# A change to a kernel

A Trainium2 kernel in raw Bass. Each change is traced through the code before it is run; then its result is given, and at the end why.

## The inputs

The reference program's inputs, by name, type and shape:

~~~text
x: float32 [3125, 64]
src: int32 [100000]
dst: int32 [100000]
edge_attr_64: float32 [100000, 64]
edge_type_16: int32 [100000]
edge_type_32: int32 [100000]
edge_weight: float32 [100000]
edge_weight1: float32 [100000, 1]
L0_gnn_W: float32 [64, 64]
L0_gnn_b: float32 [64]
L1_gnn_W: float32 [64, 64]
L1_gnn_b: float32 [64]
L1_gnn_eps: float32 []
L2_gnn_basis: float32 [30, 64, 64]
L2_gnn_coeff: float32 [32, 30]
L2_gnn_self_weight: float32 [64, 64]
L2_gnn_bias: float32 [64]
L3_gnn_weight: float32 [16, 64, 64]
~~~

## The kernel

This version passes the check below. Parts that the changes do not touch are left out, as marked.

~~~python
import concourse.bass as bass
from concourse import mybir
from contextlib import ExitStack
def gnn_stack(nc, x, src, dst, edge_attr, etype16, etype32, weight0, weight3,
              W0, b0, W1, b1, eps1, basis, coeff, self_w, b2, W3, out):
    fp32, bf16, i32, fp16 = mybir.dt.float32, mybir.dt.bfloat16, mybir.dt.int32, mybir.dt.float16
    ALU, ACT, AX = mybir.AluOpType, mybir.ActivationFunctionType, mybir.AxisListType
    P = 128
    N, D = x.shape
    E = src.shape[0]
    R2, NB = coeff.shape
    R3 = W3.shape[0]
    HALF = P // 2
    SLOTS = -(-E // P)
# ... lines 15 to 17 left out
    C = 23
    PAIRS = SLOTS // (2 * C)
    assert PAIRS * 2 * C == SLOTS
    COLS = -(-N // P)
    NPAD = COLS * P
    LASTROWS = N - (COLS - 1) * P
    G = 5
    NG = COLS // G
    GW = G * D
    HC = 2 * COLS
    HCH = COLS
    LN_EPS = 1e-5
# ... lines 30 to 38 stand in the diff
    INEXACT = dict(allow_small_or_imprecise_dtypes=True)
# ... lines 40 to 55 stand in the diff
    table0 = dram("table0", [NPAD, D])
    table1 = dram("table1", [NPAD, D])
    table2 = dram("table2", [NPAD * R2, D])
    table3 = dram("table3", [NPAD * R3, D])
# ... lines 60 to 64 left out
    def halves(vec):
# ... lines 66 to 70 left out
    with ctx:
        def sb(name, shape, dt=fp32):
            return ctx.enter_context(nc.sbuf_tensor(name, shape, dt))
        def sem(name):
            return ctx.enter_context(nc.semaphore(name))
        src_i = sb("src_i", [P, SLOTS + 2 * C], i32)
        dst_i = sb("dst_i", [P, SLOTS], i32)
        rows2 = sb("rows2", [P, SLOTS + 2 * C], i32)
        rows3 = sb("rows3", [P, SLOTS + 2 * C], i32)
        key_i = sb("key_i", [P, SLOTS], i32)
        src_lo, src_hi, dst_lo, dst_hi = (sb(n, [P, SLOTS], bf16) for n in ("src_lo", "src_hi", "dst_lo", "dst_hi"))
        edge_w = sb("edge_w", [P, SLOTS])
# ... lines 83 to 98 stand in the diff
        upper = sb("upper", [P, P])
        ones = sb("ones", [P, P])
        zero_b = sb("zero_b", [P, HALF], bf16)
        feats = sb("feats", [P, COLS, D])
        side = sb("side", [P, COLS, D])
        aggT = sb("aggT", [D, G * P])
        part_hm = sb("part_hm", [P, G, 2 * D], bf16)
# ... lines 106 to 112 stand in the diff
        tail_sum = sb("tail_sum", [P, D])
        carry_hot = sb("carry_hot", [P, NPAD])
        next_i = sb("next_i", [P, 1], i32)
        last_dst, goes_on, eps_sb, eps1p = (sb(n, [P, 1]) for n in ("last_dst", "goes_on", "eps_sb", "eps1p"))
        (deg_out, out_sqrt, out_scale, deg_in, has_in, in_clip, in_sqrt, in_scale, in_inv, col_tot, col_cum,
         end_f, end_up) = (sb(n, [P, COLS]) for n in (
# ... lines 119 to 134 left out
        rel2, rel3, self3 = ([sb(f"{n}_{part}", [P, w], bf16) for part in ("h", "m", "x")]
# ... lines 136 to 141 left out
        hot_src = [in_ytile(0, bf16), in_ytile(1, bf16),
                   ends_sum[:, :, :].rearrange("p c f -> p (c f)").bitcast(bf16).rearrange("p (c e) -> p c e", e=P)]
        ramp_src = in_ytile(2, fp16)
        psA = ctx.enter_context(nc.psum_tensor("psA", [P, 4 * BANK], fp32))
        psB = ctx.enter_context(nc.psum_tensor("psB", [P, 4 * BANK], fp32))
        keep = psB[:, 0:KF * C].rearrange("p (f t) -> p f t", t=C)
        weights = psA[:, 0:SLOTS]
        attr_ps = psA[:, 0:C * D]
# ... lines 150 to 155 stand in the diff
        tot_ps = psA[:, 2 * BANK + D:2 * BANK + D + COLS]
        carry_ps = psB[:, 0:COLS * D]
        turn_ps = psA[0:D, 2 * BANK:2 * BANK + G * P]
        turn_parts = psA[:, 2 * BANK:2 * BANK + G * P].bitcast(bf16).rearrange("p (k n) -> p k n", k=2)
        def lin_ps(q):
            return psA[:, (q % 2) * BANK:(q % 2) * BANK + GW]
        def y_ps(h):
            return psB[:, (h % 2) * 2 * BANK:(h % 2 + 1) * 2 * BANK]
        def over_cols(v, n):
            return v.unsqueeze(2).broadcast_to([P, n, D])
        def cube(t):
            return t.rearrange("p (c f) -> p c f", f=D)
# ... lines 168 to 171 left out
        s_pool = sem("ramps_made")
# ... lines 173 to 192 left out
        s_zero = sem("keep_zeroed")
# ... lines 194 to 199 stand in the diff
        s_rep = sem("nodes_replicated")
# ... lines 201 to 223 left out
        s_wparts = sem("weight_parts_ready")
        s_wt = sem("weights_multiplied")
        s_wc = sem("weights_copied")
        s_y = sem("table_product")
        s_yc = sem("table_copied")
        s_yst = [sem(f"wide_table_stored{y}") for y in range(Y)]
        s_out = sem("output_stored")
        s_go = sem("chunk_started")
        LAYER_ROWS = [src_i, src_i, rows2, rows3]
# ... lines 233 to 256 stand in the diff
        @block.sync
        def _(sp):
            sp.wait_ge(s_init, INITS)
            for n, h in enumerate(halves(src)):
                sp.dma_start(src_i[n * HALF:(n + 1) * HALF, 0:SLOTS], h).then_inc(s_src, 16)
            sp.dma_start(feats[:, 0:COLS - 1, :], by_col(x[0:(COLS - 1) * P, :])).then_inc(s_x, 16)
            sp.dma_start(feats[0:LASTROWS, COLS - 1, :], x[(COLS - 1) * P:N, :]).then_inc(s_x, 16)
            for n, h in enumerate(halves(dst)):
                sp.dma_start(dst_i[n * HALF:(n + 1) * HALF, :], h).then_inc(s_dst, 16)
            after = dst[SLOTS:SLOTS + E_HALF].rearrange("(p t) -> p t", t=SLOTS)
            sp.dma_start(next_i[0:HALF, :], after[:, 0:1], allow_slow_non_contiguous=True).then_inc(s_dst, 16)
            after = dst[HI0 + SLOTS:E].rearrange("(p t) -> p t", t=SLOTS)
            sp.dma_start(next_i[HALF:P - 1, :], after[:, 0:1], allow_slow_non_contiguous=True).then_inc(s_dst, 16)
# ... lines 270 to 277 left out
            def store_sums(layer):
# ... lines 279 to 282 left out
                def body(trip, last=False):
                    for b in range(2):
                        sp.wait_ge(s_run[b], layer * PAIRS + 1 + trip)
                        sp.dma_start(sums_pt[:, bass.ds(trip * (2 * C * D) + b * C * D, C * D)],
                                     run[b][:, :]).then_inc(s_wr[b], 16)
                        if layer == 1 and not last:
                            load_attr(b, trip * (2 * C * D) + (2 + b) * C * D)
# ... lines 290 to 295 left out
            def store_table(layer):
# ... lines 297 to 303 left out
                rel, before = WIDE[layer]
                wide = tables[layer].rearrange("(n r) f -> n (r f)", r=rel)
                for c in range(COLS):
                    sp.wait_ge(s_yc, halves_before(layer, c + 1))
                    y = (before + c) % Y
                    sp.dma_start(wide[c * P:(c + 1) * P, :], ytiles[:, y, 0:rel * D]).then_inc(s_yst[y], 16)
# ... lines 310 to 316 left out
            sp.dma_start(by_col(out[0:(COLS - 1) * P, :]), feats[:, 0:COLS - 1, :]).then_inc(s_out, 16)
            sp.dma_start(out[(COLS - 1) * P:N, :], feats[0:LASTROWS, COLS - 1, :]).then_inc(s_out, 16)
            sp.wait_ge(s_out, 32)
        @block.gpsimd
        def _(pool):
# ... lines 322 to 332 stand in the diff
            steps = [0]
# ... lines 334 to 337 left out
            def weight_parts(w, value):
                cols = value.shape[1]
                low, high = slice(0, D), slice(D, P)
                rest = run[0]
                for at in range(0, cols, 2 * BANK):
# ... lines 343 to 347 left out
                    link(nc.gpsimd.tensor_tensor(x[low], rest[low, 0:n], m[low], ALU.subtract))
# ... lines 349 to 351 left out
            weight_parts(rel3, rel3_sb[:, :])
# ... lines 353 to 360 stand in the diff
                else:
                    for y in range(Y):
                        pool.wait_ge(s_yst[y], 16 * stored(WIDE[layer][1] + COLS, y))
                def body(trip):
                    for b in range(2):
                        pool.wait_ge(s_idx[b], layer * (PAIRS + 1) + 1 + trip)
# ... lines 367 to 378 stand in the diff
                pool.wait_ge(s_endi, 1)
# ... lines 380 to 382 left out
                for c in range(COLS):
# ... lines 384 to 386 left out
                    ).then_inc(s_end[c // G], 16)
# ... lines 388 to 391 left out
        def _(act):
# ... lines 393 to 400 left out
            for h in range(2):
                half = slice(h * D, (h + 1) * D)
# ... lines 403 to 416 left out
            def spread(layer, trip, b):
                if b or not first(layer, trip):
                    act.wait_ge(s_scan[1 - b], layer * PAIRS + trip + b)
                nc.scalar.copy(keep[:, :, 1:C],
                               same[:, bass.ds(trip * (2 * C) + b * C + 1, C - 1)]
                               .unsqueeze(1).broadcast_to([P, KF, C - 1])).then_inc(s_keep, 1)
            def chunks(layer):
                act.wait_ge(s_zero, layer + 1)
                if layer in (0, 3):
                    act.wait_ge(s_w, 32 if layer == 0 else 64)
# ... lines 427 to 436 stand in the diff
                        next_chunk = (trip, 1) if b == 0 else (trip + 1, 0)
                        if b and isinstance(trip, int) and trip == PAIRS - 1:
                            next_chunk = None
                        if layer == 1:
                            if isinstance(trip, int) and trip == 0 and b == 0:
                                stage_attr(trip, b)
                                spread(layer, trip, b)
                            act.wait_ge(s_used[b], n + 1)
                            nc.scalar.activation(msgT[b][:, :, :], msgT[b][:, :, :], ACT.Relu)\
                                .then_inc(s_moved[b], 1)
                            if next_chunk:
                                stage_attr(*next_chunk)
# ... lines 449 to 458 stand in the diff
                        nc.scalar.copy(run[b][:, :].rearrange("p (t f) -> p f t", f=D),
# ... lines 460 to 466 stand in the diff
                    nc.scalar.activation(in_sqrt[:, :], in_clip[:, :], ACT.Sqrt).then_inc(s_sqrt, 1)
# ... lines 468 to 472 left out
                if layer != 1:
                    nc.scalar.copy(side[:, :, :].rearrange("p c f -> p (c f)"), carry_ps).then_inc(s_csum, 1)
                def turned(g):
                    q = layer * NG + g
                    act.wait_ge(s_xt, q - NG + 1)
                    for k, t in enumerate((hmT, hlT)):
                        nc.scalar.copy(t[:, g * G * P:(g + 1) * G * P], turn_parts[:, k, :]).then_inc(s_xT, 1)
                def table(c):
                    rel, before = WIDE[layer + 1]
# ... lines 482 to 524 left out
        def _(pe):
            def count(base, trip, b):
                pe.wait_ge(s_hot[b], 2 * (base + trip) + 2)
                for s in range(C):
                    last = nc.tensor.matmul(hist, hot_lo[b][:, :, s], hot_hi[b][:, :, s],
# ... lines 530 to 535 left out
            def pick(layer, trip, b):
                n = pick_number(layer, trip, b)
                start = isinstance(n, int) and n == 0
                def replicate(trip, b):
                    for i in range(PICKS):
                        slot = bass.ds(trip * (2 * C) + (b + 1) * C - PICKS + i, 1)
                        last = nc.tensor.transpose(node_rows[:, i, :], src_c[:, slot].broadcast_to([P, P]),
                                                   ident_h[:, :])
                    last.then_inc(s_rep, 1)
                if isinstance(trip, int) and trip == 0:
                    if not start:
                        pe.wait_ge(s_sel, PICKS * n)
                    replicate(trip, b)
                for j in range(NPP):
                    if j >= 2 or not start:
# ... lines 551 to 564 stand in the diff
                                        skip_group_check=True)
                if not start:
                    last.then_inc(s_cnt64, 1)
            def spread_degrees(n):
                pe.wait_ge(s_deg64, n)
                for h in range(2):
                    last = nc.tensor.matmul(deg_ps[h * HALF:(h + 1) * HALF, :], ident[0:HALF, 0:HALF],
                                            deg64[:, h * HCH:(h + 1) * HCH], start=True, stop=True)
                last.then_inc(s_deg, 1)
# ... lines 574 to 580 left out
            nc.tensor.transpose(psA[0:NB, BANK:BANK + R2], coeff_sb[:, :], ident[0:R2, 0:R2]).then_inc(s_wt, 1)
            PARTS = 4
            for part in range(PARTS):
                count_sources(part + 2, part + 3)
                pe.wait_ge(s_wc, 2)
                for o in range(part * D // PARTS, (part + 1) * D // PARTS):
                    last = nc.tensor.matmul(psB[0:D, o * R2:(o + 1) * R2], basis_sb[:, o:D * D:D], coeffT[:, :],
                                            start=True, stop=True)
            last.then_inc(s_wt, 1)
            count_sources(PARTS + 2, PAIRS)
# ... lines 591 to 593 left out
            pe.wait_ge(s_tparts, 1)
# ... lines 595 to 618 stand in the diff
                    last = nc.tensor.matmul(carry_ps[:, c * D:(c + 1) * D], carry_hot[:, c * P:(c + 1) * P],
                                            tail_sum[:, :], start=True, stop=True)
                last.then_inc(s_carry, 1)
                def turn_sums(g):
# ... lines 623 to 630 left out
                    for j in range(G):
                        last = nc.tensor.transpose(turn_ps[:, j * P:(j + 1) * P],
                                                   cube(agg[q % 2][:, :])[:, j, :], ident[:, :])
                    last.then_inc(s_turn, 1)
                def linear(g):
# ... lines 636 to 642 left out
                    for j in range(G):
                        out_ps = lin_ps(q)[:, j * D:(j + 1) * D]
                        if layer < 2:
# ... lines 646 to 652 stand in the diff
                    pe.wait_ge(s_parts, q - NG + 1)
                    if q > NG:
# ... lines 655 to 657 left out
                    for k, t in enumerate((part_hm, part_hl)):
                        for j in range(G):
                            last = nc.tensor.transpose(turn_parts[:, k, j * P:(j + 1) * P], t[:, j, :],
                                                       ident_b[:, :])
                    last.then_inc(s_xt, 1)
                def table(c):
                    pe.wait_ge(s_xT, 2 * (layer * NG + c // G - NG + 1))
                    rel, _ = WIDE[layer + 1]
                    w = rel2 if layer == 1 else rel3
                    for h in range(rel * D // (2 * BANK)):
                        y = halves_before(layer + 1, c) + h
                        if y >= 2:
# ... lines 670 to 676 stand in the diff
                        turn_sums(g)
                        linear(g)
# ... lines 679 to 685 left out
                pe.wait_ge(s_wparts, 1)
                for g in range(NG):
# ... lines 688 to 690 left out
                    table(c + 1)
                    linear(g + 2)
                    table(c + 2)
                    if g + 1 < NG:
                        turn_parts_of(g + 1)
# ... lines 696 to 704 stand in the diff
            steps = [0]
# ... lines 706 to 713 left out
            def split(nodes, lo, hi):
# ... lines 715 to 717 left out
                link(nc.vector.tensor_scalar(key_i[:, :], nodes, HALF.bit_length() - 1, None,
                                             ALU.logical_shift_right))
                link(nc.vector.tensor_copy(hi[:, :], key_i[:, :]))
            def hot(base, trip, b, lo, hi):
                if not (base == 0 and isinstance(trip, int) and trip == 0):
# ... lines 723 to 729 stand in the diff
            link(nc.vector.tensor_scalar(ident_b[:, :], ramp_f[:, :], part_f[:, 0:1], None, ALU.is_equal))
            link(nc.vector.tensor_copy(ident_h[:, :], ident_b[:, :]))
            nc.vector.tensor_scalar(ident[:, :], ramp_f[:, :], part_f[:, 0:1], None, ALU.is_equal).then_inc(s_const, 1)
            v.wait_ge(s_src, 32)
            split(src_i[:, 0:SLOTS], src_lo, src_hi)
            v.wait_ge(s_pool, 4)
# ... lines 736 to 745 left out
            def stage(layer, b):
                nc.vector.tensor_copy(idx[b][:, :], LAYER_ROWS[layer][:, b * C:(b + 1) * C]).then_inc(s_idx[b], 1)
# ... lines 748 to 752 left out
            for g in range(NG):
                cols = slice(g * G, (g + 1) * G)
                nc.vector.tensor_tensor(side[:, cols, :], feats[:, cols, :], over_cols(out_scale[:, cols], G),
                                        ALU.mult).then_inc(s_scaled, 1)
            def split_parts(h, m, low, value, rest):
                link(nc.vector.tensor_copy(h, value))
# ... lines 759 to 770 stand in the diff
            v.wait_ge(s_dst, 64)
            nc.vector.tensor_tensor(same[:, 1:SLOTS], dst_i[:, 1:SLOTS], dst_i[:, 0:SLOTS - 1],
                                    ALU.is_equal).then_inc(s_same, 1)
            nc.vector.memset(same[:, 0:1], 0.0).then_inc(s_same, 1)
            v.wait_ge(s_same, 2)
            nc.vector.memset(same[HALF:HALF + 1, OVERLAP:OVERLAP + 1], 0.0).then_inc(s_same, 1)
# ... lines 777 to 790 left out
            def place(layer, trip, b, j):
                n = pick_number(layer, trip, b)
                v.wait_ge(s_mul, PICKS * n + 2 * j + 2)
                at = (C - PICKS + 2 * j) * D
                nc.vector.tensor_reduce(got[b][:, at:at + 2 * D].rearrange("p (s f) -> p s f", f=D),
                                        picked(pair_number(b, j)).rearrange("p s k f -> p s f k"),
                                        AX.X, ALU.add).then_inc(s_filled, 1)
            def select(layer, trip, b, slots):
                n = pick_number(layer, trip, b)
                if slots[0] == 0:
                    v.wait_ge(s_rep, n + 1)
                for i in slots:
                    j, s = i // 2, i % 2
                    if i >= HOTS or not (isinstance(n, int) and n == 0):
                        v.wait_ge(s_mul, PICKS * n + i - HOTS + 1)
                    nc.vector.tensor_tensor(
                        hot_src[i % HOTS], node_rows[:, i, :].unsqueeze(1)
# ... lines 808 to 821 stand in the diff
                        if not first(layer, trip):
                            v.wait_ge(s_run[b], n)
                        rows = got[b][:, :].rearrange("p (t f) -> p t f", f=D)
                        msg = msgT[b][:, :, :].rearrange("p f t -> p t f")
                        if layer in (0, 3):
                            nc.vector.tensor_tensor(msg, rows, weights[:, at].unsqueeze(2).broadcast_to([P, C, D]),
                                                    ALU.mult).then_inc(s_used[b], 1)
                        elif layer == 1:
                            v.wait_ge(s_aps, 2 * trip + b + 1)
                            nc.vector.tensor_tensor(msg, rows, attr_ps.rearrange("p (t f) -> p t f", f=D),
# ... lines 832 to 840 stand in the diff
                            v.wait_ge(s_scan[1 - b], n + b)
                        nc.vector.scalar_tensor_tensor(
                            msgT[b][:, :, 0], msgT[1 - b][:, :, C - 1], same[:, bass.ds(trip * (2 * C) + b * C, 1)],
                            msgT[b][:, :, 0], ALU.mult, ALU.add).then_inc(s_mixed, 1)
# ... lines 845 to 863 stand in the diff
                v.wait_ge(s_cnt64, 2)
                nc.vector.tensor_copy(deg64[:, :], hist).then_inc(s_deg64, 1)
# ... lines 866 to 887 left out
            def sum_ends(layer, g):
                q = layer * NG + g
                cols = slice(g * G, (g + 1) * G)
# ... lines 891 to 897 left out
                add = nc.vector.tensor_tensor(a, ends, side[:, cols, :].rearrange("p c f -> p (c f)"), ALU.add)
                if layer in (0, 2):
                    link(add)
                    scale = in_scale if layer == 0 else in_inv
                    add = nc.vector.tensor_tensor(cube(a), cube(a), over_cols(scale[:, cols], G), ALU.mult)
                add.then_inc(s_agg, 1)
            def finish(layer, g):
# ... lines 905 to 933 left out
                nc.vector.tensor_tensor(f, cube(tb[:, :]), over_cols(row_inv[:, :], G), ALU.mult).then_inc(s_new, 1)
                v.wait_ge(s_new, q + 1)
            def feature_parts(layer, g):
# ... lines 937 to 939 left out
                f = feats[:, g * G:(g + 1) * G, :]
                link(split_parts(part_hm[:, :, 0:D], part_hm[:, :, D:2 * D], part_hl[:, :, D:2 * D], f,
                                 cube(ta[:, :])))
                nc.vector.tensor_copy(part_hl[:, :, 0:D], part_hm[:, :, 0:D]).then_inc(s_parts, 1)
            for layer in range(4):
# ... lines 945 to 952 stand in the diff
                    nc.vector.memset(keep[:, :, 0], 0.0).then_inc(s_zero, 1)
                if layer in (0, 2):
                    nc.vector.tensor_tensor(resid[:, :, :], feats[:, :, :],
                                            bias[layer][:, :].unsqueeze(1).broadcast_to([P, COLS, D]),
                                            ALU.add).then_inc(s_resid, 1)
                chunks(layer)
# ... lines 959 to 962 left out
                if layer == 1:
                    v.wait_ge(s_carry, 2)
                    nc.vector.scalar_tensor_tensor(
                        side[:, :, :].rearrange("p c f -> p (c f)"), feats[:, :, :].rearrange("p c f -> p (c f)"),
                        eps1p[:, 0:1], carry_ps, ALU.mult, ALU.add).then_inc(s_csum, 1)
# ... lines 968 to 978 left out
_OUTS = [((3125, 64), 'float32')]
# ... lines 980 to 997 left out
    got = tuple(r.results[0][f"out_{i}_dram"] for i in range(len(_OUTS)))
    return got[0]
~~~

## The check

Each version is built for the chip and then run in the instruction-level simulator with its race detector on. The run must end, and the outputs must be finite and agree with the reference within bounds. A version can fail by a data race, a semaphore race, a deadlock, NaN or inf, wrong values, a read of memory that it has not written, or a refusal by the build. The simulator fills memory that was never written with NaN and refuses most reads of bytes that still belong to an earlier tile. The race detector takes semaphore waits and drains, with what follows from them, as order. Queue order serves between TensorE's matmuls and transposes, except in the row-tile case below; on another engine it does not order a compute instruction's write after an earlier compute instruction's read, whatever the distance. It also counts as data races, when nothing orders them, two engines on one PSUM bank and 32-partition quadrant, reads included; two matmuls from different row tiles of one tiling mode into one bank and quadrant; and two Pool instructions in which different Q7 cores both read or both write the same 16 partitions, the cores being counted from each operand's start partition. A wait on an engine's compute instruction covers its earlier compute instructions. Most reads of SBUF or PSUM bytes last written under another tensor's name are refused, padding included.

## Change 1, to the kernel above

~~~diff
--- before.py
+++ after.py
@@ -30,9 +30,11 @@
     BANK = 512
     KF = BANK // C
     PICKS = 6
+    ALL_PICKS = [PICKS, PICKS, 2, 3]
     NPP = PICKS // 2
     CENTER = NPAD // 2
     HOTS = 3
+    REL_HOTS = {2: 2, 3: 3}
     PICKED_CHUNKS = 2 * PAIRS - 2
     PARAMS = 16 * 12
     INITS = 8
@@ -40,16 +42,13 @@
     Y = 3
     def stored(n, y):
         return (n + Y - 1 - y) // Y
-    def whole(layer, trip, b):
-        return layer > 1 or (isinstance(trip, int) and (trip, b) in ((0, 0), (PAIRS - 1, 1)))
+    def whole(trip, b):
+        return isinstance(trip, int) and (trip, b) in ((0, 0), (PAIRS - 1, 1))
     def rows_in(layer, trip, b):
-        before = sum(C * PAIRS - (PICKS * (PAIRS - 1) if l < 2 else 0) for l in range(layer))
-        if layer < 2:
-            extra = PICKS if b == 0 or whole(layer, trip, b) else 0
-            rows = (C - PICKS) * trip + (C - PICKS + extra + before)
-        else:
-            rows = C * trip + (C + before)
-        return 16 * rows
+        before = sum(C * PAIRS - ALL_PICKS[l] * (PAIRS - 1) for l in range(layer))
+        some = C - ALL_PICKS[layer]
+        extra = ALL_PICKS[layer] if b == 0 or whole(trip, b) else 0
+        return 16 * (some * trip + (some + extra + before))
     assert NG * G == COLS and COLS == 25 and PICKS % 2 == 0 and PICKS % HOTS == 0 and PICKS > HOTS and CENTER <= 2048
     def dram(name, shape):
         return nc.dram_tensor(name, shape, fp32, kind="Internal").ap()
@@ -83,16 +82,28 @@
         same = sb("same", [P, SLOTS])
         idx = [sb(f"idx{b}", [P, C], i32) for b in range(2)]
         got = [sb(f"got{b}", [P, C * D]) for b in range(2)]
-        attr = [sb(f"attr{b}", [P, C * D]) for b in range(2)]
+        attr_mem = sb("attr_mem", [P, 2 * C * D])
+        attr = [attr_mem[:, b * C * D:(b + 1) * C * D] for b in range(2)]
+        masked = attr_mem[:, 0:R2 * D].rearrange("p (r f) -> p r f", f=D)
         msgT = [sb(f"msgT{b}", [P, D, C]) for b in range(2)]
         run = [sb(f"run{b}", [P, C * D]) for b in range(2)]
-        hot_lo = [sb(f"hot_lo{b}", [P, HALF, C], bf16) for b in range(2)]
-        hot_hi = [sb(f"hot_hi{b}", [P, HC, C], bf16) for b in range(2)]
+        HIST = (HALF + HC) * C
+        hist_mem = sb("hist_mem", [P, 3 * HIST], bf16)
+        def hist_low(n):
+            return hist_mem[:, n * HIST:n * HIST + HALF * C].rearrange("p (w t) -> p w t", t=C)
+        def hist_high(n):
+            return hist_mem[:, n * HIST + HALF * C:(n + 1) * HIST].rearrange("p (w t) -> p w t", t=C)
+        hot_lo, hot_hi = [hist_low(0), hist_low(1)], [hist_high(0), hist_high(1)]
+        ramp_lo = hist_low(2)
+        ramp_hi = hist_high(2)
         src_c = sb("src_c", [P, SLOTS], fp16)
+        node_base = sb("node_base", [P, COLS], fp16)
+        pick_type_i = sb("pick_type_i", [P, 3], i32)
+        pick_type = sb("pick_type", [P, 3])
+        pick_mask = sb("pick_mask", [P, 3, R2])
+        picked_T = [sb(f"picked_T{b}", [P, 2, P], bf16) for b in range(2)]
         ident_h = sb("ident_h", [P, P], fp16)
         ramp_f = sb("ramp_f", [P, P])
-        ramp_lo = sb("ramp_lo", [P, HALF, C], bf16)
-        ramp_hi = sb("ramp_hi", [P, HC, C], bf16)
         part_f = sb("part_f", [P, 1])
         ident = sb("ident", [P, P])
         ident_b = sb("ident_b", [P, P], bf16)
@@ -106,7 +117,8 @@
         part_hl = sb("part_hl", [P, G, 2 * D], bf16)
         parts = sb("parts", [P, 2 * NPAD], bf16)
         hmT, hlT = parts[:, 0:NPAD], parts[:, NPAD:2 * NPAD]
-        table_parts = parts[:, 0:COLS * 3 * D].rearrange("p (c f) -> p c f", f=3 * D)
+        table_parts = [m[:, 0:COLS * 3 * D].rearrange("p (c f) -> p c f", f=3 * D)
+                       for m in (parts, hist_mem, hist_mem, hist_mem)]
         ends_sum = sb("ends_sum", [P, COLS, D])
         zero_row = sb("zero_row", [1, D])
         resid = sb("resid", [P, COLS, D])
@@ -150,6 +162,10 @@
         node_rows = psB[:, BANK:BANK + PICKS * P // 2].bitcast(fp16).rearrange("p (s e) -> p s e", e=P)
         def picked(at):
             return psB[:, (2 + at % 2) * BANK:(2 + at % 2) * BANK + 6 * D].rearrange("p (s k f) -> p s k f", s=2, k=3)
+        def picked_ps(at):
+            return psA[:, (2 + at % 2) * BANK:(2 + at % 2) * BANK + 2 * P].rearrange("p (k e) -> p k e", k=2)
+        def rel_ps(h):
+            return (psB[:, 2 * BANK:4 * BANK], psA[:, 0:2 * BANK])[h]
         hist = psA[0:HALF, 3 * BANK:3 * BANK + HC]
         deg_ps = psA[:, 2 * BANK + 2 * D:2 * BANK + 2 * D + HCH]
         cum_ps = psA[:, 2 * BANK:2 * BANK + COLS]
@@ -194,6 +210,15 @@
         s_wps = sem("weights_in_psum")
         s_aps = sem("attr_in_psum")
         s_relc = sem("relations_copied")
+        s_ramp = sem("source_ramp_copied")
+        s_rrep = sem("rel_nodes_replicated")
+        s_type = sem("rel_types_ready")
+        s_rsel = sem("rel_source_hots_made")
+        s_rmul = sem("rel_features_picked")
+        s_rcop = sem("rel_features_copied")
+        s_prod = sem("rel_products_made")
+        s_msk = sem("rel_products_masked")
+        s_put = sem("rel_picks_placed")
         s_rel2 = sem("relations_doubled")
         s_pv = sem("pool_steps")
         s_tparts = sem("table_parts_ready")
@@ -233,24 +258,29 @@
         WIDE = {2: (R2, 0), 3: (R3, COLS)}
         def halves_before(layer, c):
             return 2 * c if layer == 2 else 2 * COLS + c
-        def trips(eng, layer, body):
-            if layer < 2:
-                body(0)
-                with eng.Fori(1, PAIRS - 2) as trip:
-                    body(trip)
-                body(PAIRS - 2)
-                body(PAIRS - 1)
-            else:
-                with eng.Fori(0, PAIRS) as trip:
-                    body(trip)
+        def trips(eng, body):
+            body(0)
+            with eng.Fori(1, PAIRS - 2) as trip:
+                body(trip)
+            body(PAIRS - 2)
+            body(PAIRS - 1)
         def first(layer, trip):
             return layer == 0 and isinstance(trip, int) and trip == 0
-        def following(layer, trip, b):
-            if layer > 1 or (isinstance(trip, int) and trip == PAIRS - 1):
+        def following(trip, b):
+            if isinstance(trip, int) and trip == PAIRS - 1:
                 return None
             return (trip, 1) if b == 0 else (trip + 1, 0)
         def pick_number(layer, trip, b):
             return 2 * trip + (layer * PICKED_CHUNKS + b - 1)
+        def rel_slots(layer, trip, b):
+            k = ALL_PICKS[layer]
+            return 2 * k * trip + (k * (b - 1) + (layer - 2) * ALL_PICKS[2] * PICKED_CHUNKS)
+        def rel_halves(layer, trip, b):
+            k = ALL_PICKS[layer] * HALVES[layer]
+            return 2 * k * trip + (k * (b - 1) + (layer - 2) * ALL_PICKS[2] * HALVES[2] * PICKED_CHUNKS)
+        def some(count):
+            return not (isinstance(count, int) and count <= 0)
+        HALVES = {2: R2 * D // (2 * BANK), 3: R3 * D // (2 * BANK)}
         def pair_number(b, j):
             return NPP * (b + 1) + j
         block = ctx.enter_context(nc.Block())
@@ -322,11 +352,12 @@
             made = [
                 nc.gpsimd.iota(ramp_f[:, :], pattern=[[1, P]], base=0, channel_multiplier=0, **INEXACT),
                 nc.gpsimd.iota(part_f[:, :], pattern=[[0, 1]], base=0, channel_multiplier=1, **INEXACT),
-                nc.gpsimd.iota(ramp_lo[:, :, :], pattern=[[1, HALF], [0, C]], base=0, channel_multiplier=0, **INEXACT),
-                nc.gpsimd.iota(ramp_hi[:, :, :], pattern=[[1, 2], [2, HCH], [0, C]], base=0, channel_multiplier=0,
+                nc.gpsimd.iota(ramp_lo, pattern=[[1, HALF], [0, C]], base=0, channel_multiplier=0, **INEXACT),
+                nc.gpsimd.iota(ramp_hi, pattern=[[1, 2], [2, HCH], [0, C]], base=0, channel_multiplier=0,
                                **INEXACT),
                 nc.gpsimd.iota(carry_hot[:, :], pattern=[[1, NPAD]], base=0, channel_multiplier=0, **INEXACT),
                 nc.gpsimd.memset(ones[:, :], 1.0),
+                nc.gpsimd.iota(node_base[:, :], pattern=[[P, COLS]], base=-CENTER, channel_multiplier=1, **INEXACT),
             ]
             for ins in made:
                 ins.then_inc(s_pool, 1)
@@ -353,8 +384,6 @@
             pool.wait_ge(s_rel2, 16)
             weight_parts(rel2, rel2_sb)
             pool.sem_inc(s_wparts, 1)
-            nc.gpsimd.iota(ramp_src, pattern=[[P, COLS], [0, P]], base=-CENTER, channel_multiplier=1,
-                           **INEXACT).then_inc(s_pool, 1)
             def gather_edges(layer):
                 if layer < 2:
                     pool.wait_ge(s_table, 16 * NG * (layer + 1))
@@ -367,12 +396,12 @@
                         if not first(layer, trip):
                             pool.wait_ge(s_used[b], layer * PAIRS + trip)
                         pool.sem_inc(s_go, 1)
-                        for s in range(C if whole(layer, trip, b) else C - PICKS):
+                        for s in range(C if whole(trip, b) else C - ALL_PICKS[layer]):
                             nc.gpsimd.indirect_dma_start(
                                 out=got[b][:, s * D:(s + 1) * D], out_offset=None, in_=tables[layer],
                                 in_offset=bass.IndirectOffsetOnAxis(ap=idx[b][:, s:s + 1], axis=0),
                             ).then_inc(s_got[b], 16)
-                trips(pool, layer, body)
+                trips(pool, body)
             def gather_ends(layer):
                 for b in range(2):
                     pool.wait_ge(s_wr[b], 16 * PAIRS * (layer + 1))
@@ -427,10 +456,27 @@
                     if layer == 0:
                         act.wait_ge(s_wc, 2)
                     nc.scalar.copy(weights, edge_w[:, :]).then_inc(s_wps, 1)
+                if layer != 1:
+                    act.wait_ge(s_wparts, 1)
+                    act.wait_ge(s_pool, 7)
+                    if layer:
+                        for y in range(Y):
+                            act.wait_ge(s_yst[y], 16 * stored(WIDE[layer][1] + COLS, y))
+                    nc.scalar.copy(ramp_src, node_base[:, :].unsqueeze(2).broadcast_to([P, COLS, P]))\
+                        .then_inc(s_ramp, 1)
+                def copy_picked(trip, b):
+                    slots = rel_slots(layer, trip, b)
+                    halves = rel_halves(layer, trip, b)
+                    for i in range(ALL_PICKS[layer]):
+                        at = (ALL_PICKS[layer] * (b + 1) + i) % 2
+                        act.wait_ge(s_rmul, slots + i + 1)
+                        if some(halves + HALVES[layer] * (i - 1)):
+                            act.wait_ge(s_prod, halves + HALVES[layer] * (i - 1))
+                        nc.scalar.copy(picked_T[at][:, :, :], picked_ps(at)).then_inc(s_rcop, 1)
                 def stage_attr(trip, b):
                     act.wait_ge(s_attr[b], 32 * (trip + 1))
                     act.wait_ge(s_used[1 - b], layer * PAIRS + trip + b)
-                    nc.scalar.copy(attr_ps, attr[b][:, :]).then_inc(s_aps, 1)
+                    nc.scalar.copy(attr_ps, attr[b]).then_inc(s_aps, 1)
                 def body(trip):
                     n = layer * PAIRS + trip
                     for b in range(2):
@@ -449,10 +495,14 @@
                         elif layer == 2:
                             spread(layer, trip, b)
                             act.wait_ge(s_got[b], rows_in(layer, trip, b))
+                            if not whole(trip, b):
+                                act.wait_ge(s_put, rel_slots(layer, trip, b) + ALL_PICKS[layer])
                             nc.scalar.copy(msgT[b][:, :, :].rearrange("p f t -> p t f"),
                                            got[b][:, :].rearrange("p (t f) -> p t f", f=D)).then_inc(s_used[b], 1)
                         else:
                             spread(layer, trip, b)
+                        if layer > 1 and following(trip, b):
+                            copy_picked(*following(trip, b))
                         act.wait_ge(s_scan[b], n + 1)
                         if not first(layer, trip):
                             act.wait_ge(s_wr[b], n * 16)
@@ -460,7 +510,7 @@
                                        msgT[b][:, :, :]).then_inc(s_run[b], 1)
                         if layer == 1 and next_chunk:
                             spread(layer, *next_chunk)
-                trips(act, layer, body)
+                trips(act, body)
             def nodes(layer):
                 if layer == 0:
                     act.wait_ge(s_clip, 2)
@@ -551,14 +601,14 @@
                         pe.wait_ge(s_filled, NPP * n + j - 1)
                     for s in range(2):
                         i = 2 * j + s
-                        if i == PICKS - 2 and following(layer, trip, b):
+                        if i == PICKS - 2 and following(trip, b):
                             pe.wait_ge(s_sel, PICKS * (n + 1))
-                            replicate(*following(layer, trip, b))
+                            replicate(*following(trip, b))
                         pe.wait_ge(s_sel, PICKS * n + i + 1)
                         for c in range(COLS):
                             last = nc.tensor.matmul(
                                 picked(pair_number(b, j))[:, s, :, :].rearrange("p k f -> p (k f)"),
-                                hot_src[i % HOTS][:, c, :], table_parts[:, c, :], start=(c == 0), stop=(c == COLS - 1))
+                                hot_src[i % HOTS][:, c, :], table_parts[layer][:, c, :], start=(c == 0), stop=(c == COLS - 1))
                         last.then_inc(s_mul, 1)
             def bound(start):
                 last = nc.tensor.matmul(hist, zero_b[:, :], zero_b[:, 0:HC], start=start, stop=not start,
@@ -595,24 +645,56 @@
             pe.wait_ge(s_relc, 1)
             def beside_chunks(trip):
                 for b in range(2):
-                    if following(0, trip, b):
-                        pick(0, *following(0, trip, b))
+                    if following(trip, b):
+                        pick(0, *following(trip, b))
                     count(PAIRS, trip, b)
-            trips(pe, 0, beside_chunks)
+            trips(pe, beside_chunks)
             bound(False)
             spread_degrees(2)
             pe.wait_ge(s_clip, 2)
             nc.tensor.matmul(cum_ps, upper[:, :], deg_in[:, :], start=True, stop=True)
             nc.tensor.matmul(tot_ps, ones[:, :], deg_in[:, :], start=True, stop=True).then_inc(s_cum, 1)
-            def picks(trip):
-                for b in range(2):
-                    if following(1, trip, b):
-                        pick(1, *following(1, trip, b))
-            def by_parts(out_ps, c, w, cols):
-                at = slice(c * P, (c + 1) * P)
-                for n, (x_part, w_part) in enumerate(((hmT, w[0]), (hmT, w[1]), (hlT, w[2]))):
-                    last = nc.tensor.matmul(out_ps, x_part[:, at], w_part[:, cols], start=(n == 0), stop=(n == 2))
+            def by_parts(out_ps, hm, hl, w, cols):
+                for n, (x_part, w_part) in enumerate(((hm, w[0]), (hm, w[1]), (hl, w[2]))):
+                    last = nc.tensor.matmul(out_ps, x_part, w_part[:, cols], start=(n == 0), stop=(n == 2))
                 return last
+            def pick_rel(layer, trip, b):
+                K, H = ALL_PICKS[layer], HALVES[layer]
+                slots, halves = rel_slots(layer, trip, b), rel_halves(layer, trip, b)
+                w = rel2 if layer == 2 else rel3
+                if some(slots):
+                    pe.wait_ge(s_rsel, slots)
+                for i in range(K):
+                    slot = bass.ds(trip * (2 * C) + (b + 1) * C - K + i, 1)
+                    last = nc.tensor.transpose(node_rows[:, i, :], src_c[:, slot].broadcast_to([P, P]),
+                                               ident_h[:, :])
+                last.then_inc(s_rrep, 1)
+                def products(i):
+                    at = (K * (b + 1) + i) % 2
+                    pe.wait_ge(s_rcop, slots + i + 1)
+                    for h in range(H):
+                        if some(halves + H * (i - 1) + h + 1):
+                            pe.wait_ge(s_msk, halves + H * (i - 1) + h + 1)
+                        for k in range(2):
+                            col = (2 * h + k) * BANK
+                            last = by_parts(rel_ps(h)[:, k * BANK:(k + 1) * BANK], picked_T[at][:, 0, :],
+                                            picked_T[at][:, 1, :], w, slice(col, col + BANK))
+                        last.then_inc(s_prod, 1)
+                for i in range(K):
+                    at = (K * (b + 1) + i) % 2
+                    pe.wait_ge(s_rsel, slots + i + 1)
+                    if some(slots + i - 1):
+                        pe.wait_ge(s_rcop, slots + i - 1)
+                    for k in range(2):
+                        for c in range(COLS):
+                            last = nc.tensor.matmul(picked_ps(at)[:, k, :],
+                                                    table_parts[layer][:, c, k * D:(k + 2) * D],
+                                                    hot_src[i % REL_HOTS[layer]][:, c, :],
+                                                    start=(c == 0), stop=(c == COLS - 1))
+                    last.then_inc(s_rmul, 1)
+                    if i:
+                        products(i - 1)
+                products(K - 1)
             def nodes(layer):
                 pe.wait_ge(s_tail, layer + 1)
                 for c in range(COLS):
@@ -646,7 +728,8 @@
                             last = nc.tensor.matmul(out_ps, aggT[:, j * P:(j + 1) * P], wT[:, layer, :],
                                                     start=True, stop=True)
                         else:
-                            last = by_parts(out_ps, g * G + j, self3, slice(0, D))
+                            at = slice((g * G + j) * P, (g * G + j + 1) * P)
+                            last = by_parts(out_ps, hmT[:, at], hlT[:, at], self3, slice(0, D))
                     last.then_inc(s_lin, 1)
                 def turn_parts_of(g):
                     q = layer * NG + g
@@ -670,7 +753,8 @@
                             pe.wait_ge(s_yc, y - 1)
                         for k in range(2):
                             col = (2 * h + k) * BANK
-                            last = by_parts(y_ps(y)[:, k * BANK:(k + 1) * BANK], c, w, slice(col, col + BANK))
+                            last = by_parts(y_ps(y)[:, k * BANK:(k + 1) * BANK], hmT[:, c * P:(c + 1) * P],
+                                            hlT[:, c * P:(c + 1) * P], w, slice(col, col + BANK))
                         last.then_inc(s_y, 1)
                 if layer in (0, 3):
                     for g in range(NG):
@@ -696,9 +780,15 @@
                     table(c + 3)
                     table(c + 4)
             for layer in range(4):
-                if layer == 1:
-                    pe.wait_ge(s_tparts, 2)
-                    trips(pe, 1, picks)
+                if layer:
+                    pe.wait_ge(s_tparts, layer + 1)
+                    if layer > 1:
+                        pe.wait_ge(s_yc, halves_before(layer, COLS))
+                    def picks(trip):
+                        for b in range(2):
+                            if following(trip, b):
+                                (pick if layer == 1 else pick_rel)(layer, *following(trip, b))
+                    trips(pe, picks)
                 nodes(layer)
         @block.vector
         def _(v):
@@ -723,7 +813,7 @@
                     v.wait_ge(s_cnt[b], base + trip)
                 at = bass.ds(trip * (2 * C) + b * C, C)
                 for t, ramp, part, w in ((hot_lo, ramp_lo, lo, HALF), (hot_hi, ramp_hi, hi, HC)):
-                    nc.vector.tensor_tensor(t[b][:, :, :], ramp[:, :, :],
+                    nc.vector.tensor_tensor(t[b], ramp,
                                             part[:, at].unsqueeze(1).broadcast_to([P, w, C]),
                                             ALU.is_equal).then_inc(s_hot[b], 1)
             v.wait_ge(s_pool, 2)
@@ -759,12 +849,12 @@
                 link(nc.vector.tensor_tensor(rest, value, h, ALU.subtract))
                 link(nc.vector.tensor_copy(m, rest))
                 return nc.vector.tensor_tensor(low, rest, m, ALU.subtract)
-            def split_table(table):
-                h, m, low = (table_parts[:, :, k * D:(k + 1) * D] for k in range(3))
+            def split_table(layer, table):
+                m, h, low = (table_parts[layer][:, :, k * D:(k + 1) * D] for k in range(3))
                 split_parts(h, m, low, table[:, :, :], resid[:, :, :]).then_inc(s_tparts, 1)
             for g in range(NG):
                 v.wait_ge(s_scaled, g + 1)
-            split_table(side)
+            split_table(0, side)
             v.wait_ge(s_relc, 1)
             nc.vector.memset(keep[:, :, 0], 0.0).then_inc(s_zero, 1)
             v.wait_ge(s_pool, 6)
@@ -808,14 +898,56 @@
                         .broadcast_to([P, COLS, P]), ramp_src, ALU.is_equal).then_inc(s_sel, 1)
                     if s == 1 and j:
                         place(layer, trip, b, j - 1)
+            def select_rel(layer, trip, b):
+                K, R = ALL_PICKS[layer], WIDE[layer][0]
+                n = pick_number(layer - 2, trip, b)
+                slots = rel_slots(layer, trip, b)
+                at = bass.ds(trip * (2 * C) + (b + 1) * C - K, K)
+                nc.vector.tensor_scalar(pick_type_i[:, 0:K], LAYER_ROWS[layer][:, at], R - 1, None,
+                                        ALU.bitwise_and).then_inc(s_type, 1)
+                v.wait_ge(s_type, 3 * n + 1)
+                nc.vector.tensor_copy(pick_type[:, 0:K], pick_type_i[:, 0:K]).then_inc(s_type, 1)
+                v.wait_ge(s_type, 3 * n + 2)
+                nc.vector.tensor_tensor(pick_mask[:, 0:K, 0:R], ramp_f[:, 0:R].unsqueeze(1).broadcast_to([P, K, R]),
+                                        pick_type[:, 0:K].unsqueeze(2).broadcast_to([P, K, R]),
+                                        ALU.is_equal).then_inc(s_type, 1)
+                v.wait_ge(s_rrep, n + 1)
+                for i in range(K):
+                    if some(slots + i - REL_HOTS[layer] + 1):
+                        v.wait_ge(s_rmul, slots + i - REL_HOTS[layer] + 1)
+                    nc.vector.tensor_tensor(
+                        hot_src[i % REL_HOTS[layer]], node_rows[:, i, :].unsqueeze(1)
+                        .broadcast_to([P, COLS, P]), ramp_src, ALU.is_equal).then_inc(s_rsel, 1)
+            def place_rel(layer, trip, b):
+                K, H, R = ALL_PICKS[layer], HALVES[layer], WIDE[layer][0]
+                slots, halves = rel_slots(layer, trip, b), rel_halves(layer, trip, b)
+                v.wait_ge(s_type, 3 * pick_number(layer - 2, trip, b) + 3)
+                for i in range(K):
+                    if some(slots + i):
+                        v.wait_ge(s_put, slots + i)
+                    for h in range(H):
+                        v.wait_ge(s_prod, halves + H * i + h + 1)
+                        half = slice(h * R // H, (h + 1) * R // H)
+                        nc.vector.tensor_tensor(masked[:, half, :], cube(rel_ps(h)),
+                                                over_cols(pick_mask[:, i, half], R // H), ALU.mult)\
+                            .then_inc(s_msk, 1)
+                    v.wait_ge(s_msk, halves + H * (i + 1))
+                    to = (C - K + i) * D
+                    nc.vector.tensor_reduce(got[b][:, to:to + D], masked[:, 0:R, :].rearrange("p r f -> p f r"),
+                                            AX.X, ALU.add).then_inc(s_put, 1)
             def chunks(layer):
                 def body(trip):
                     n = layer * PAIRS + trip
                     for b in range(2):
+                        nxt = following(trip, b)
                         at = bass.ds(trip * (2 * C) + b * C, C)
-                        if layer < 2 and isinstance(trip, int) and (trip, b) == (0, 0):
-                            select(layer, *following(layer, trip, b), range(PICKS))
-                        if not whole(layer, trip, b):
+                        if layer < 2 and nxt and whole(trip, b):
+                            select(layer, *nxt, range(PICKS))
+                        if layer > 1 and nxt and whole(trip, b):
+                            select_rel(layer, *nxt)
+                        if layer > 1 and not whole(trip, b):
+                            v.wait_ge(s_put, rel_slots(layer, trip, b) + ALL_PICKS[layer])
+                        if layer < 2 and not whole(trip, b):
                             place(layer, trip, b, NPP - 1)
                             v.wait_ge(s_filled, NPP * (pick_number(layer, trip, b) + 1))
                         v.wait_ge(s_got[b], rows_in(layer, trip, b))
@@ -832,9 +964,11 @@
                                                     ALU.add).then_inc(s_used[b], 1)
                         nc.vector.tensor_copy(idx[b][:, :], LAYER_ROWS[layer][
                             :, bass.ds(trip * (2 * C) + (2 + b) * C, C)]).then_inc(s_idx[b], 1)
+                        if layer > 1 and nxt and not whole(trip, b):
+                            select_rel(layer, *nxt)
                         v.wait_ge(s_used[b], n + 1)
-                        if following(layer, trip, b) and not whole(layer, trip, b):
-                            select(layer, *following(layer, trip, b), range(1, PICKS))
+                        if layer < 2 and nxt and not whole(trip, b):
+                            select(layer, *nxt, range(1, PICKS))
                         if layer == 1:
                             v.wait_ge(s_moved[b], trip + 1)
                         if b or not first(layer, trip):
@@ -845,19 +979,21 @@
                         v.wait_ge(s_mixed, 2 * n + b + 1)
                         v.wait_ge(s_keep, 2 * n + b + 1)
                         for f in range(0, D, KF):
-                            some = msgT[b][:, f:min(f + KF, D), :].rearrange("p f t -> p (f t)")
+                            block_of = msgT[b][:, f:min(f + KF, D), :].rearrange("p f t -> p (f t)")
                             last = nc.vector.tensor_tensor_scan(
-                                some, keep[:, 0:min(KF, D - f), :].rearrange("p f t -> p (f t)"), some,
+                                block_of, keep[:, 0:min(KF, D - f), :].rearrange("p f t -> p (f t)"), block_of,
                                 0.0, ALU.mult, ALU.add)
                         last.then_inc(s_scan[b], 1)
                         if layer == 0:
                             hot(PAIRS, trip, b, dst_lo, dst_hi)
-                        if following(layer, trip, b) and following(layer, *following(layer, trip, b)):
-                            select(layer, *following(layer, *following(layer, trip, b)), [0])
+                        if layer < 2 and nxt and following(*nxt):
+                            select(layer, *following(*nxt), [0])
+                        if layer > 1 and nxt:
+                            place_rel(layer, *nxt)
                 if layer in (0, 3):
                     v.wait_ge(s_wps, 1 if layer == 0 else 2)
-                v.wait_ge(s_pool, 7)
-                trips(v, layer, body)
+                v.wait_ge(s_ramp, max(layer, 1))
+                trips(v, body)
                 v.wait_ge(s_scan[1], (layer + 1) * PAIRS)
                 nc.vector.tensor_copy(tail_sum[:, :], msgT[1][:, :, C - 1]).then_inc(s_tail, 1)
             def degrees():
@@ -945,13 +1081,14 @@
                 if layer:
                     stage(layer, 0)
                     stage(layer, 1)
-                if layer == 1:
-                    split_table(feats)
+                if layer:
+                    split_table(layer, feats)
                 if layer:
                     if layer > 1:
                         v.wait_ge(s_yc, halves_before(layer, COLS))
                     nc.vector.memset(keep[:, :, 0], 0.0).then_inc(s_zero, 1)
                 if layer in (0, 2):
+                    v.wait_ge(s_tparts, layer + 1)
                     nc.vector.tensor_tensor(resid[:, :, :], feats[:, :, :],
                                             bias[layer][:, :].unsqueeze(1).broadcast_to([P, COLS, D]),
                                             ALU.add).then_inc(s_resid, 1)
~~~

### Trace

1. Hunks in order.
- Constants: `ALL_PICKS = [6, 6, 2, 3]`, `REL_HOTS`; `whole` and `rows_in` rewritten.
- SBUF: `attr_mem` (with `masked` over it) and `hist_mem` (hot tiles and ramps inside) replace separate tensors. New: `node_base`, `pick_type_i`, `pick_type`, `pick_mask`, `picked_T`. `table_parts` becomes one view per layer.
- PSUM: `picked_ps` on psA banks 2 and 3; `rel_ps` on psB banks 2-3 and psA banks 0-1.
- Nine semaphores; loop helpers; `rel_slots`, `rel_halves`, `some`.
- Pool: `node_base` iota replaces the `ramp_src` iota; fewer gathers in layers 2 and 3.
- ACT: ramp copy, `copy_picked`, an `s_put` wait.
- PE: `pick_rel`, `by_parts` with operands passed in, picks for layers 1 to 3.
- DVE: `split_table` per layer with h and m swapped, `select_rel`, `place_rel`, an `s_tparts` wait before `resid`.

2. Shapes. `halves_before` gives two halves per column in layer 2 and one in layer 3, so R2 = 32 and R3 = 16, giving `HALVES` 2 and 1. `masked` needs 32*64 = 2048 of `attr_mem`'s 2*23*64 = 2944 columns. HIST = (64+50)*23 = 2622, so `hist_mem` has 7866 elements; `table_parts` needs 25*192 = 4800. That covers hot sets 0 and 1 (up to 5244) and leaves the ramps alone. Each alias stays within one tensor name. Growth is about 1.5 KiB; no total can be formed from the printed lines.

3. Gather counts. Non-whole chunks gather C-K rows. For b=0, trip 0 gives some+K and each later trip adds some: `some*trip + some + extra`. For b=1 the extra K comes only at (PAIRS-1, 1). Each b omits K rows in PAIRS-1 trips, matching `before`. The counts agree.

4. Does overwriting `hist_mem` in layer 1 race with counting? DVE has passed `v.wait_ge(s_cnt64, 2)`, signalled by PE after the last `count`, and PE had waited for the `s_hot` writes. Layers 2 and 3 rewrite the table after DVE has waited for PE's last picks (`s_mul`, then `s_prod`). Closed. `hmT`/`hlT` stay live for layer 2's self product, and that is why layer 2 is off `parts`.

5. Does `split_table` ruin `resid`? It uses `resid` as scratch, then layer 2 waits `s_tparts, layer + 1` = 3 before rewriting it. The increments are 1, 2, 3, 4 for layers 0 to 3. `finish` ends with a wait on `s_new`, ordering earlier reads. The `resid` reads in `finish` are left out; the printed code forms it only in layers 0 and 2.

6. The ramp. `s_pool` 7 is now the seventh instruction of `made`. The values run from -1600 to 1599, exact in fp16. ACT waits `s_wparts` (so Pool's use of the staging tiles is over), and in layers 2 and 3 every `s_yst` of 25 or 50 stores. DVE's `s_ramp` waits are 1, 1, 2, 3 against increments in layers 0, 2 and 3. DVE therefore writes the hot tiles only after the table stores have left `ytiles`. Later table copies follow PE's `s_y`, after PE's picks and so after DVE's selects. Closed.

7. Algebra. `m, h, low` stand at columns 0, 64 and 128. k=0 picks the stack [m; h], k=1 [h; low]. The ordinary path uses `part_hm` = [h | m] and `part_hl` = [h | low]. The products are hm with w[0], hm with w[1], hl with w[2]. The swap is harmless if both halves of the first two weights are equal. The lines of `weight_parts` are partly left out, but `x[low] = rest - m` agrees with a low part against h and, above, h against low. One-hot selection yields bf16 parts exactly, so the bf16 copy loses nothing. `node_rows[:, i, e]` holds edge e's source on each partition, so `picked_T` is features by edges, and the product has edges on partitions, as `pick_mask` has.

8. Column and type order. `wide` lays a node as (r f); half h covers relations h*16 to h*16+15 with 64 columns each, matching `masked[:, half, :]`. The type is `rows & (R-1)`, right for rows formed as source*R+type, which the `(n r)` table layout implies. The multiply has one PSUM input, as the Trainium skill's PSUM page requires of VectorE.

9. Slot counters. Layer 2: `rel_slots(2, 0, 1)` = 0, middle trip t with b=0 gives 4t-2, b=1 gives 4t. The last chunk (PAIRS-1, 0) starts at 4*PAIRS-6 and ends at 4*PAIRS-4 = 2*PICKED_CHUNKS, where layer 3 starts. Parity `(K*(b+1)+i) % 2`: layer 3 runs 0,1,0 then 1,0,1, so alternation holds, also across the layers.

10. Reuse of each buffer.
- `picked_ps(at)`: PE waits `s_rcop` slots+i-1, the copy of slot i-2.
- `picked_T[at]`: ACT waits `s_prod` halves+H*(i-1), the products of slot i-2.
- `rel_ps(h)`: PE waits `s_msk` halves+H*(i-1)+h+1, the same half of the previous slot.
- hot tile: DVE waits `s_rmul` slots+i-REL_HOTS+1. For layer 2, i=0: slots-1, exactly slot slots-2.
- `node_rows`: PE waits `s_rsel` slots before the transposes.
All close.

11. DVE against itself. `pick_type_i`, `pick_type` and `pick_mask` are each read after `s_type` 3n+1, 3n+2, 3n+3; their rewrites follow waits that cover those reads, `s_msk` for the mask. `masked` is rewritten after `s_put` slots+i. On layer 2's first slot that wait is skipped, but ACT's last read of `attr` was covered by `s_aps` in layer 1, and no attribute load is issued on the last trip. `got[1-b]` is written at the end of a body after its reader was awaited by `s_used`; gathers touch other columns.

12. Banks. In layer 2, ACT and DVE use `keep` in psB bank 0, `node_rows` is in bank 1, products in psB 2-3 and psA 0-1, picks in psA 2 or 3. In layer 3 `weights` is in psA from column 0; the product uses only psB 2-3. At entry PE waits `s_yc` and `s_tparts`, so table products and `lin_ps` have been consumed; `turn_parts` was consumed through `s_xT`. At exit `s_tail` covers DVE and, through DVE's `s_keep` waits, ACT's writes to `keep`; PE's own `s_rcop` waits cover ACT's copies of the picks. PE's two k groups in one bank are sequential: the second start clears bits, not data. No conflict.

13. Can the three engines lock? Middle chunk X of layer 2: DVE selects next, needing `s_rrep`; PE has finished the previous pick since DVE placed it. DVE then waits `s_used` and `s_keep`, both issued by ACT before `copy_picked(next)`. DVE scans, then `place_rel` waits `s_prod`; ACT is in `copy_picked`, needing `s_rmul` from selected slots. For i=1 it needs `s_prod` ≥ halves, already reached. Layer 3, i=2 needs halves+1: products of slot 0, which wait for ACT's copy of slot 0, already issued, and for the earlier masks. ACT then waits the scan, already issued by DVE. PE's later products wait masks that DVE makes in turn. The first chunk selects at its top, the last has no `following`. No cycle.

14. Names: `some` as a function is shadowed only inside `rows_in`; the scan's variable was renamed `block_of`. Padding rows in `feats` already pass through the table products, so the new split brings no new unwritten read in sight.

15. Weighing: the riskiest new access is DVE writing `hot_src` and ACT writing `ramp_src` over `ytiles` in layers 2 and 3; `act.wait_ge(s_yst[y], ...)` with `v.wait_ge(s_ramp, max(layer, 1))` closes it. Left open are SBUF space and left-out lines. The forecast is that the version passes.

Verdict before the run: it passes the check (chance of passing: 82 in 100).

### Result

The version passed the check.

## Why change 1 passed

A near version failed with a data race:

~~~text
PsumBankConflict: PSUM bank conflict (core 0): Activation READ(psB) and the earlier PE WRITE(psB) both use PSUM bank 5, partitions 0-31, and nothing orders them: the earlier instruction is PE instruction #12127 and engine Activation is only synchronized with PE instructions through #12119.
Prior Instruction I-7103 :  PE Matmult out=[dt.float16@psB_set+1152:[[4096, 128], [1, 128]]] in=[dt.float16@ident_h_set:[[128, 128], [1, 128]], dt.float16@src_c_set+45:[[782, 128], [0, 128]]] start_tensor_calc=True stop_tensor_calc=True is_transpose=True tile_size=(128, 128) tile_position=(0, 0)  update:S[rel_nodes_replicated]++1
[cut]
~~~

From that version to this one:

~~~diff
--- before.py
+++ after.py
@@ -783,4 +783,6 @@
                 if layer:
                     pe.wait_ge(s_tparts, layer + 1)
+                    if layer > 1:
+                        pe.wait_ge(s_yc, halves_before(layer, COLS))
                     def picks(trip):
                         for b in range(2):
@@ -1087,4 +1089,5 @@
                     nc.vector.memset(keep[:, :, 0], 0.0).then_inc(s_zero, 1)
                 if layer in (0, 2):
+                    v.wait_ge(s_tparts, layer + 1)
                     nc.vector.tensor_tensor(resid[:, :, :], feats[:, :, :],
                                             bias[layer][:, :].unsqueeze(1).broadcast_to([P, COLS, D]),
~~~

The place most easily broken is the entry to the layer 2 and 3 picks. There `pick_rel` issues its first transposes into `node_rows`, which starts at column BANK of psB: the message's bank 5, taking psA as banks 0 to 3. The wide table's products also pass through psB: `y_ps(0)` covers its first two banks, and they are copied out before the table is stored.

`pe.wait_ge(s_tparts, layer + 1)` orders PE after DVE's split, not after those copies. The added `pe.wait_ge(s_yc, halves_before(layer, COLS))` does: 50 halves before layer 2, 75 before layer 3.

The near version lacked that wait. Its message pairs an Activation READ of psB with the PE transpose that updates `rel_nodes_replicated`, at psB+1152 in fp16: 1024 for the bank plus 128, so i = 1, with slot column 45, the last of chunk (0, 1). The reader is likely the table copy; the message does not name its line. The deciding rule is the check's, and the Trainium skill's PSUM page agrees: two engines on one bank and quadrant need an order, reads included.

The second differing line, `v.wait_ge(s_tparts, layer + 1)`, orders the `resid` rewrite after the split that reads `resid` as scratch. No run shown isolates it.

On a chip. No chip run of this version is shown, and a pass in the simulator leaves that open.

The trace in hindsight. The forecast was right. Step 12 decided it: "At entry PE waits `s_yc` and `s_tparts`, so table products and `lin_ps` have been consumed" names the wait whose absence failed. Step 5 names the other differing wait with its count, 3 for layer 2.

Step 14's "`some` as a function is shadowed only inside `rows_in`" holds in the printed code, though `weight_parts` and other bodies are partly unseen. Step 4's reason does not reach layer 1: the kernel above kept layer 1's split table in `parts` and passed, so the live `hmT` and `hlT` do not explain that move. Recounted, the other printed counts hold.

Step 7 on `weight_parts`, step 8 on the row formula, step 5 on the `resid` reads and step 12 on `lin_ps` lean on left-out lines. The pass settles those doubts and the SBUF space for the simulator check. Step 2's growth of about 1.5 KiB was an estimate, not a total.

To carry over. When PE work moves into a PSUM bank that an earlier phase used, check that PE waits for the other engine's last read of that bank, not only for its own operands to be ready.
